# A change to a kernel

A Trainium2 kernel in raw Bass. Each change is traced through the code before it is run; then its result is given, and at the end why.

## The inputs

The reference program's inputs, by name, type and shape:

~~~text
L0_attn_x: float32 [32, 512, 256]
L0_attn_Wq: float32 [256, 256]
L0_attn_bq: float32 [256]
L0_attn_Wk: float32 [256, 256]
L0_attn_bk: float32 [256]
L0_attn_Wv: float32 [256, 256]
L0_attn_bv: float32 [256]
L0_attn_Wo: float32 [256, 256]
L0_attn_bo: float32 [256]
L0_ffn_ln_gamma: float32 [256]
L0_ffn_ln_beta: float32 [256]
L0_ffn_fc1_q: int32 [256, 1024]
L0_ffn_fc1_scales: float32 [2, 1024]
L0_ffn_fc1_bias: float32 [1024]
L0_ffn_fc2_q: int32 [1024, 256]
L0_ffn_fc2_scales: float32 [8, 256]
L0_ffn_fc2_bias: float32 [256]
~~~

## The kernel

This version passes the check below. Parts that the changes do not touch are left out, as marked.

~~~python
from contextlib import ExitStack
import concourse.bass as bass
from concourse import mybir
import numpy as np
F32 = mybir.dt.float32
F32R = mybir.dt.float32r
I32 = mybir.dt.int32
ALU = mybir.AluOpType
ACT = mybir.ActivationFunctionType
P = 128
EPS = 1e-5
class Event:
    def __init__(self, sem, per, step=1, early=0):
        self.sem, self.per, self.step, self.early = sem, per, step, early
    def done(self, instruction):
        return instruction.then_inc(self.sem, self.step)
    def value(self, batch, k):
        return (batch + self.early) * (self.per * self.step) + (k + 1) * self.step
class Waiter:
    def __init__(self, engine, i):
        self.engine, self.i, self.known = engine, i, {}
    def alone(self, event, shift=0, k=None):
        self.need(event, shift, k)
        self.engine.sem_inc(self.idle, 1)
    def need(self, event, shift=0, k=None):
        k = event.per - 1 if k is None else k
        if self.known.get((id(event), shift), -1) >= k:
            return
        self.known[(id(event), shift)] = k
        value = event.value(self.i + shift, k)
        if not isinstance(value, int) or value > 0:
            self.engine.wait_ge(event.sem, value)
def build(nc, x, wq_t, bq, wk_t, bk, wv_t, bv, wo_t, bo, gamma, beta, q1, sc1, b1, q2, sc2, b2, out):
    B, S, D = x.shape
    F = q1.shape[1]
    HEADS = 16
    HD = D // HEADS
    C = S // P
    T = D // P
    HT = HEADS // T
    FT = F // P
    HALF = P // 2
    U = C * T
# ... lines 44 to 47 left out
    SLOTS = 4
# ... lines 49 to 51 left out
    with ExitStack() as ctx:
        def sb(name, shape, dtype=F32):
            return ctx.enter_context(nc.sbuf_tensor(name, shape, dtype))
        def bank(name):
            return ctx.enter_context(nc.psum_tensor(name, [P, 512], F32))
        def sem(name):
# ... lines 58 to 60 left out
        w1_q = sb("w1_q", [P, T, F], F32R)
        w2_hi, w2_lo = sb("w2_hi", [P, FT, D], F32R), sb("w2_lo", [P, FT, D], F32R)
# ... lines 63 to 66 left out
        ones = sb("ones", [P, 1])
        table_warm = sb("table_warm", [P, 1])
# ... lines 69 to 72 left out
        scale_1 = sb("scale_1", [P, T, FT])
        bias_1 = sb("bias_1", [P, FT])
        beta_w1 = sb("beta_w1", [P, T, FT])
        bias_1in = sb("bias_1in", [P, FT])
        gamma_c, beta_c, bv_c = sb("gamma_c", [P, T]), sb("beta_c", [P, T]), sb("bv_c", [P, T])
# ... lines 78 to 81 left out
        x_hat = sb("x_hat", [P, C, D])
# ... lines 83 to 85 left out
        qk = sb("qk", [P, T, S])
        rden_tok = sb("rden_tok", [P, T, C, HT])
        k_stack, q_stack = sb("k_stack", [ROWS, T, PAIRS, S], F32R), sb("q_stack", [ROWS, T, PAIRS, 2, S], F32R)
        k_tok = sb("k_tok", [P, C, D])
        v_pad = sb("v_pad", [P, C, HT * T // 2, 4, HD])
        probs = [sb(f"probs{n}", [P, HT, P]) for n in range(2)]
        state = sb("state", [P, 3, P])
        gt_hi, gt_lo = sb("gt_hi", [P, T, S], F32R), sb("gt_lo", [P, T, S], F32R)
        x1 = sb("x1", [P, C, D])
        hn2 = x_hat
        res = sb("res", [P, C, D])
        silu_f = sb("silu_f", [P, SLOTS, S])
        k_hi, k_lo = (silu_f[:, n * T:(n + 1) * T, :] for n in range(2))
        q_hi, q_lo = (tile_[:, :, :].rearrange("p h q -> p (h q)").rearrange("p (t s) -> p t s", t=T) for tile_ in probs)
        s_hi, s_lo = sb("s_hi", [P, FT, S], F32R), sb("s_lo", [P, FT, S], F32R)
        stats1, stats2 = sb("stats1", [P, C, 6]), sb("stats2", [P, C, 6])
# ... lines 102 to 135 stand in the diff
            return BORROWED[use] if use in BORROWED else ring[RING[use]]
        def ev(name, per, **more):
            return Event(sem(name), per, **more)
# ... lines 139 to 143 left out
        xhat = ev("xhat", 1)
        e_xb = ev("e_xb", 1)
        xt_pe, xt_h, xt_l = ev("xt_pe", T), ev("xt_h", T), ev("xt_l", T)
        qk_pe, qk_exp, qk_clip, phi = ev("qk_pe", 2 * T), ev("qk_exp", 2 * T), ev("qk_clip", 2 * T), ev("phi", 2 * T)
        v_pe, v_sb = ev("v_pe", C // 2), ev("v_sb", C)
        kt_pe, kt_sb = ev("kt_pe", C // 2), ev("kt_sb", C // 2)
        kcum, qkcum = ev("kcum", T), ev("qkcum", T)
# ... lines 151 to 164 left out
        upd_pe, snap = ev("upd_pe", T * (C - 1)), ev("snap", T * (C - 1))
        av_pe = ev("av_pe", U)
        den_pe, rden, rspread, rb_pe, rb_sb = ev("den_pe", 1), ev("rden", 1), ev("rspread", 1), ev("rb_pe", T), ev("rb_sb", T)
# ... lines 168 to 178 stand in the diff
        silu, sh, sl = ev("silu", FT, **F_), ev("sh", FT, **F_), ev("sl", FT, **F_)
        z_pe, e_out = ev("z_pe", C // 2, **F_), ev("e_out", C // 2, **F_)
        store = ev("store", 2, step=16, **F_)
        Waiter.idle = sem("idle")
        p_const, p_bias, p_dma = sem("p_const"), sem("p_bias"), sem("p_dma")
        p_zero, p_late = sem("p_zero"), sem("p_late")
# ... lines 185 to 191 stand in the diff
        def batch_shift(use):
            return -1 if use in FFN_USES else 1 if use in NEXT_USES else 0
        def free_bank(w, use, present):
# ... lines 195 to 208 stand in the diff
                return
            n = USES.index(use)
            m = n - 1
            while m > n - 1 - len(USES):
                earlier = m < 0
                other = USES[m % len(USES)]
                shift = batch_shift(other) - earlier
                exists = other in present or (earlier and not (isinstance(w.i, int) and w.i + shift >= B))
                exists = exists and not (isinstance(w.i, int) and w.i + shift < 0)
                if RING[other] == RING[use] and exists:
                    event, k = LAST_READ[other]
                    w.need(event, shift, k)
                    return
                m -= 1
# ... lines 223 to 229 left out
        def pe_projection(e, w, n, m, s, present):
# ... lines 231 to 234 left out
            cols = slice(m * P, (m + 1) * P)
# ... lines 236 to 245 left out
        def pe_transposes(e, w, src, t, use, present, event, chunk_ready=None):
            free_bank(w, use, present)
            for c in range(C):
                if chunk_ready:
# ... lines 250 to 256 stand in the diff
                w.need(xhat, 1)
                for t in range(T):
                    pe_transposes(e, w, x_hat, t, f"xt{t}", present, xt_pe)
            def ffn_in():
                for t in range(T):
                    pe_transposes(e, w, hn2, t, f"ht{t}", present, ht_pe, lambda c: w.need(e_hn2, -1, c))
            def fc1(j):
                if not Fn:
                    return
# ... lines 266 to 275 stand in the diff
                w.need(sh, -1)
                w.need(sl, -1)
# ... lines 278 to 285 left out
            def fc2_group(j):
# ... lines 287 to 291 left out
                for c in range(C):
# ... lines 293 to 295 left out
                    e.matmul(z, s_hi[:, j, toks], w2_hi[:, j, :], start=(j == 0 and h == 0), stop=False,
                             skip_group_check=True)
                    e.matmul(z, s_hi[:, j, toks], w2_lo[:, j, :], start=False, stop=False, skip_group_check=True)
                    last = e.matmul(z, s_lo[:, j, toks], w2_hi[:, j, :], start=False, stop=(j == FT - 1),
                                    skip_group_check=True)
                    if j == FT - 1 and h:
                        z_pe.done(last)
            def k_transposes(n):
                w.need(phi, 0, 2)
                free_bank(w, f"kt{n}", present)
                for h in range(2):
                    for t in range(T):
                        c = 2 * n + h
                        last = e.transpose(ring_bank(f"kt{n}")[:, (h * T + t) * P:(h * T + t + 1) * P],
                                           phi_k[:, t, c * P:(c + 1) * P], ident[:, :])
# ... lines 311 to 323 stand in the diff
                        need_masked(w, u - 1, r)
                    for n in range(2):
                        pair = 2 * r + n
                        last = e.matmul(sc[r][:, 2 * n * P:2 * (n + 1) * P], k_stack[:, t, pair, toks],
                                        q_stack[:, t, pair, :, toks], start=True, stop=True)
                sc_pe.done(last)
# ... lines 330 to 336 left out
            def update_state(u):
                t, c = divmod(u, C)
                if c == C - 1:
                    return
# ... lines 341 to 352 stand in the diff
                    need_masked(w, u, r)
# ... lines 354 to 359 stand in the diff
                            num[t][32 * pair:32 * pair + 32, c * P:(c + 1) * P],
                            v_pad[:, c, t * HT // 2 + pair, 2 * odd:2 * odd + 2, :],
                            probs[u % 2][:, 2 * pair + odd, :],
# ... lines 363 to 370 stand in the diff
                                        start=(t == 0 and c == 0), stop=True, skip_group_check=True)
                den_pe.done(last)
# ... lines 373 to 379 left out
            def project_kq(m):
                if N:
                    w.need(xt_l, 1)
                    pe_projection(e, w, "k", m, 1, present)
                    pe_projection(e, w, "q", m, 1, present)
            def project_v(n):
                if A:
# ... lines 387 to 410 stand in the diff
                scores(1)
                update_state(1)
# ... lines 413 to 425 left out
            if preparation:
                preparation()
            project_kq(0)
            if A:
# ... lines 430 to 435 stand in the diff
                w.need(at_l)
                for n in range(2):
# ... lines 438 to 443 stand in the diff
            w.need(sc_pe, 0, u)
            if u >= 2:
# ... lines 446 to 448 left out
            masked[r].done(e.tensor_tensor(
                half_probs(u, r), sc[r][:, :].rearrange("p (h q) -> p h q", h=HV),
# ... lines 451 to 456 stand in the diff
            w.alone(ln1_st, s)
            for c in range(C):
                last = e.bn_aggr(mv1[:, c, :], stats1[:, c, :])
            ln1_mv.done(last)
            w.need(ln1_mv, s)
            ln1_ve.done(e.tensor_scalar(ve1[:, :], mv1[:, :, 1], EPS, None, ALU.add))
        def ve_x_hat(e, w, s, c):
            w.need(ln1_r, s)
            w.need(xt_pe, s - 1)
            last = e.tensor_scalar(x_hat[:, c, :], x_in[:, c, :], mv1[:, c, 0:1], rstd1[:, c:c + 1],
                                   ALU.subtract, ALU.mult)
            if c == C - 1:
                xhat.done(last)
# ... lines 470 to 476 stand in the diff
                w.need(qk_exp, s, n)
                w.need(av_pe, s - 1, m * C + C - 1)
# ... lines 479 to 497 left out
            def ffn_scaled(j):
                w.need(f_pe, -1, T * j)
                if j >= SLOTS:
# ... lines 501 to 507 stand in the diff
                    return
                if not A and j + 1 < FT:
                    ffn_scaled(j + 1)
# ... lines 511 to 517 stand in the diff
                    for t in range(T):
                        w.need(q_out[t], 0)
                for r in range(1 if u in POOL_MASKS else 2):
                    mask_half(e, w, u, r)
            def snapshot(u):
# ... lines 523 to 531 left out
                    w.need(av_pe, -1)
# ... lines 533 to 539 stand in the diff
                attn.done(e.tensor_tensor(qk[:, t, :], num[t][:, :], qk[:, t, :], ALU.mult))
            def final(n):
                w.need(z_pe, -1, n)
                w.need(e_res, -1)
                w.need(store, -2)
                cs = slice(2 * n, 2 * n + 2)
# ... lines 546 to 554 stand in the diff
                        out=gt_lo[:, t, :], in0=ring_bank(f"ht{t}")[:, :], scalar=gamma_c[:, t:t + 1],
                        in1=gt_hi[:, t, :].bitcast(F32), op0=ALU.mult, op1=ALU.subtract))
            if N:
                for c in range(C):
                    ve_x_hat(e, w, 1, c)
# ... lines 560 to 572 stand in the diff
                mask(1)
                snapshot(1)
            for u in range(2, U):
                if u < 7:
                    ffn_sum(u + 1)
                if A:
                    mask(u)
# ... lines 580 to 585 stand in the diff
            if A:
                ve_lo(e, w, qk[:, 0, :], gt_hi, gt_lo, 0, at_h, 0, at_l)
            if preparation[1]:
# ... lines 589 to 604 left out
            if Fn:
                final(0)
            if N:
# ... lines 608 to 613 stand in the diff
                    e_x1.done(e.tensor_tensor(x1[:, cs, :], ring_bank(f"wo{n}")[:, :].rearrange("p (c d) -> p c d", c=2),
                                              xb[:, cs, :], ALU.add))
                w.need(e_x1)
# ... lines 617 to 620 left out
                for c in range(C):
                    last = e.bn_aggr(mv2[:, c, :], stats2[:, c, :])
                ln2_mv.done(last)
# ... lines 624 to 640 stand in the diff
                event.done(e.activation(hi[:, t, :], ring_bank(use)[:, :], ACT.Copy))
            def ffn_scaled(j):
                if not (Fn and A):
# ... lines 644 to 649 left out
                f_a.done(e.activation(silu_f[:, j % SLOTS, :], ring_bank(f"f{j}a")[:, :], ACT.Identity,
                                      bias=bias_1[:, j:j + 1], scale=scale_1[:, 0, j:j + 1]))
            def ffn_silu(j):
                if not Fn:
                    return
                slot = silu_f[:, j % SLOTS, :]
# ... lines 656 to 668 left out
            def exponentials(t, s):
                for n in (2 * t, 2 * t + 1):
# ... lines 671 to 678 left out
                    qk_clip.done(e.activation(part, qk_bank(is_q, m)[:, :], ACT.Relu,
# ... lines 680 to 733 stand in the diff
                    w.need(rb_pe, 0, t)
                    rb_sb.done(e.activation(qk[:, t, :], ring_bank(f"rb{t}")[:, :], ACT.Copy))
# ... lines 736 to 752 left out
            def attention_hi(t):
                if A:
                    w.need(attn, 0, t)
                    w.need(f_pe, -1)
                    at_h.done(e.activation(gt_hi[:, t, :], qk[:, t, :], ACT.Copy))
# ... lines 758 to 763 stand in the diff
            if N:
# ... lines 765 to 771 left out
        def po_norm(e, w, s):
# ... lines 773 to 779 stand in the diff
                    return
# ... lines 781 to 788 stand in the diff
                if A and j in POOL_MASKS:
                    w.need(copied, 0, POOL_MASKS.index(j))
                    po_masked.done(e.tensor_tensor(half_probs(j, 1), half_probs(j, 1),
                                                   causal[:, None, :].to_broadcast([P, HV, P]), ALU.mult))
                if A and j == FT - 2:
                    w.need(x_again, 0)
                    e_xb.done(e.tensor_tensor(xb[:, :, :], xb[:, :, :], bias_o[:, None, :].to_broadcast([P, C, D]), ALU.add))
                ffn_lo(j)
            if Fn:
                w.need(res_m, -1)
                e_res.done(e.tensor_tensor(res[:, :, :], res[:, :, :], bias_2[:, None, :].to_broadcast([P, C, D]), ALU.add))
            if N:
                for t in range(T):
                    w.need(kcum, 1, t)
                    w.need(phi, 1, 2 * t + 1)
                    qkcum.done(e.tensor_tensor(qk[:, t, :], qk[:, t, :], phi_q[:, t, :], ALU.mult))
            if A:
                w.need(ln2_ve, 0)
# ... lines 807 to 812 stand in the diff
        def sp_load_again(e, w, s, batch):
            w.need(e_x1, s - 1)
            x_again.done(e.dma_start(xb[:, :, :], x_v[batch]))
        def sp_stack(e, w, t, s):
            w.need(e_kl, s, t)
            for n, part in enumerate((k_hi, k_lo)):
                e.dma_start(k_rows[t, n], part[:, t, :]).then_inc(k_out[t].sem, 16)
            w.need(e_ql, s, t)
            for n, part in enumerate((q_hi, q_lo)):
                e.dma_start(q_rows[t, n], part[:, t, :]).then_inc(q_out[t].sem, 16)
            w.need(k_out[t], s)
            for n, part in enumerate((0, 1, 0)):
                e.dma_start(k_stack[2 * HD * n:2 * HD * (n + 1), t, :, :].bitcast(F32),
                            k_rows[t, part].rearrange("(g r) n -> r g n", g=PAIRS)).then_inc(k_in[t].sem, 16)
            w.need(q_out[t], s)
            for n, part in enumerate((0, 0, 1)):
                for odd in range(2):
                    first = HD * (2 * n + odd)
                    e.dma_start(q_stack[first:first + HD, t, :, odd, :].bitcast(F32),
                                q_rows[t, part].rearrange("(g a r) n -> a r g n", g=PAIRS, a=2)[odd])\
                        .then_inc(q_in[t].sem, 16)
        def sp_iteration(e, i, A, Fn, N, N2, preparation=None):
# ... lines 835 to 848 left out
            if N:
                sp_load_again(e, w, 1, i + 1)
# ... lines 851 to 869 stand in the diff
        def per_feature(ap):
# ... lines 871 to 874 left out
        def _(e):
            e.dma_start(x_in[:, :, :], x_v[0]).then_inc(load.sem, 16)
            src = {"q": wq_t, "k": wk_t, "v": wv_t, "o": wo_t}
            for n in WORDER:
                e.dma_start(stage_of(n), src[n].rearrange("(t p) n -> p t n", p=P)).then_inc(p_wdma[n], 16)
# ... lines 880 to 893 stand in the diff
            sp_iteration(e, -1, False, False, True, True, lambda: e.wait_ge(p_v, V_W1))
# ... lines 895 to 900 stand in the diff
                sp_iteration(e, i, True, True, True, True)
            sp_iteration(e, B - 2, True, True, True, False)
            sp_iteration(e, B - 1, True, True, False, False)
            sp_iteration(e, B, False, True, False, False)
            e.wait_ge(store.sem, store.value(B - 1, 1))
        @block.scalar
        def _(e):
            with nc.allow_non_contiguous_dma("small bias vectors, a feature per partition"):
                for dst, src in ((bias_qk[:, 0, :], bq), (bias_qk[:, 1, :], bk)):
                    e.dma_start(dst, per_feature(src)).then_inc(p_bias, 16)
                for dst, src in ((bv_c[:, :], bv), (beta_c[:, :], beta), (gamma_c[:, :], gamma)):
                    e.dma_start(dst, per_feature(src)).then_inc(p_dma, 16)
            e.wait_ge(p_const, 5)
            e.activation(table_warm[:, 0:1], ones[:, 0:1], ACT.Exp)
# ... lines 915 to 928 stand in the diff
                e.memset(tile_[:], value).then_inc(p_const, 1)
            e.memset(ones[:, :], 1.0).then_inc(p_const, 1)
            e.memset(minus_half[:, :, :], -0.5).then_inc(p_const, 1)
            e.wait_ge(p_const, 6)
            n = 6
            def select(ap, compare, base, pattern, mult, fill):
                nonlocal n
                e.affine_select(out=ap, in_=ap, compare_op=compare, fill=fill, base=base, pattern=pattern,
                                channel_multiplier=mult).then_inc(p_const, 1)
                n += 1
                e.wait_ge(p_const, n)
# ... lines 940 to 943 left out
            select(head_one[:, :], ALU.is_ge, 0, [[-HD, HT]], 1, 0.0)
            select(head_one[:, :], ALU.is_ge, HD - 1, [[HD, HT]], -1, 0.0)
# ... lines 946 to 956 stand in the diff
            def weights_lo(names):
                for n in names:
                    e.wait_ge(p_split_a, WORDER.index(n) + 1)
                    e.tensor_tensor(w_lo[n][:, :, :], stage_of(n), w_hi[n][:, :, :].bitcast(F32), ALU.subtract)\
                        .then_inc(p_split_v, 1)
            def projections():
                weights_lo("kq")
                e.wait_ge(p_bias, 16 * 2)
# ... lines 965 to 989 stand in the diff
                e.tensor_tensor(bias_1[:, :], beta_w1[:, 0, :], bias_1in[:, :], ALU.add).then_inc(p_v, 1)
            def weights_2_lo():
                for n in range(2):
                    e.wait_ge(p_split_a, len(WORDER) + 1 + n)
# ... lines 994 to 1019 stand in the diff
           L0_ffn_fc2_q, L0_ffn_fc2_scales, L0_ffn_fc2_bias):
# ... lines 1021 to 1037 left out
~~~

## The check

Each version is built for the chip and then run in the instruction-level simulator with its race detector on. The run must end, and the outputs must be finite and agree with the reference within bounds. A version can fail by a data race, a semaphore race, a deadlock, NaN or inf, wrong values, a read of memory that it has not written, or a refusal by the build. The simulator fills memory that was never written with NaN and refuses most reads of bytes that still belong to an earlier tile.

## Change 1, to the kernel above

~~~diff
--- before.py
+++ after.py
@@ -102,34 +102,36 @@
         mv1, mv2 = sb("mv1", [P, C, 2]), sb("mv2", [P, C, 2])
         ve1, rstd1 = sb("ve1", [P, C]), sb("rstd1", [P, C])
         ln2_in, ln2_rstd = sb("ln2_in", [P, 2, C]), sb("ln2_rstd", [P, 2, C])
-        res_mul, res_add = sb("res_mul", [P, C]), sb("res_add", [P, C])
+        res_mul, res_add, hn2_add = (sb(n, [P, C]) for n in ("res_mul", "res_add", "hn2_add"))
         stage_qkvo = {n: t for n, t in zip("qkvo", (phi_q, phi_k, k_tok[:, 0:T, :], k_tok[:, T:2 * T, :]))}
         def flat(ap):
             return ap.rearrange("p a n -> p (a n)")
         def by_group(ap):
             return ap.rearrange("p (g n) -> p g n", n=D)
         w1_i = [flat(tile_[:, :, :]).bitcast(I32) for tile_ in (res, xb)]
-        w2_i = [by_group(v_pad[:, 2 * n:2 * n + 2, :, :, :].rearrange("p c r a x -> p (c r a x)")).bitcast(I32) for n in range(2)]
-        sc2_b = [x_hat, x1]
-        w2_f = [res, x1]
+        w2_i = [by_group(flat(silu_f[:, 2 * n:2 * n + 2, :])).bitcast(I32) for n in range(2)]
+        w2_f = sc2_b = [res, x1]
         k_rows, q_rows = (nc.dram_tensor(f"{n}_rows", [T, 2, P, S], F32, kind="Internal").ap() for n in "kq")
         num = [bank(f"num{t}") for t in range(T)]
         state_acc = bank("state_acc")
         sc = [bank(f"sc{r}") for r in range(2)]
         ring = [bank(f"ring{n}") for n in range(3)]
-        RING = {"v1": 1, "ht0": 2, "ht1": 1, "f1a": 0, "f1b": 2, "f2a": 1, "f2b": 0, "f3a": 2, "f3b": 1, "rb0": 0,
+        RING = {"ht0": 0, "v1": 2, "kt1": 1, "f1a": 0, "f1b": 2, "f2a": 1, "f2b": 0, "f3a": 2, "f3b": 1, "rb0": 0,
                 "f4a": 2, "f4b": 1, "f5a": 0, "f5b": 2, "rb1": 1, "f6a": 0, "f6b": 2, "f7a": 1, "f7b": 0,
-                "xt0": 2, "xt1": 1, "k0": 0, "q0": 1, "z0": 2, "wo0": 1, "z1": 0}
+                "xt0": 2, "xt1": 1, "k0": 0, "q0": 1, "z0": 0, "wo0": 2, "z1": 1}
         USES = list(RING)
         NEXT_USES = {"xt0", "xt1", "k0", "q0"}
-        BORROWED = {"v0": state_acc, "kt0": sc[0], "kt1": sc[1], "f0a": num[0], "f0b": num[1], "wo1": num[0]}
+        BORROWED = {"v0": state_acc, "kt0": state_acc, "ht1": num[0], "f0a": num[0], "f0b": num[1], "wo1": num[0]}
         FFN_USES = {"ht0", "ht1", "z0", "z1"} | {f"f{j}{ab}" for j in range(FT) for ab in "ab"}
         def qk_bank(is_q, m):
             return sc[is_q] if m else ring_bank("kq"[is_q] + "0")
-        DEN = slice(T * P, T * P + U * HT)
+        DEN = slice(0, U * HT)
         def den_acc(t, c):
-            n = T * P + (t * C + c) * HT
-            return state_acc[:, n:n + HT]
+            n = (t * C + c) * HT
+            return num[1][:, n:n + HT]
+        TAIL = ((num[0], num[1]), (state_acc, ring[0]), (ring[1], ring[2]))
+        def ffn_bank(j, t, A):
+            return ring_bank(f"f{j}{'ab'[t]}") if A else TAIL[j % 3][t]
         def z_bank(n, A):
             return ring_bank(f"z{n}") if A else sc[n]
         def ring_bank(use):
@@ -168,11 +170,11 @@
         attn, at_h, at_l = ev("attn", T), ev("at_h", T), ev("at_l", T)
         wo_pe, e_x1 = ev("wo_pe", C // 2), ev("e_x1", C // 2)
         ln2_st, ln2_mv, ln2_ve, ln2_r = ev("ln2_st", 1), ev("ln2_mv", 1), ev("ln2_ve", 1), ev("ln2_r", 1)
-        res_c = ev("res_c", 1)
+        res_c, ln2_b = ev("res_c", 1), ev("ln2_b", 1)
         x_again = ev("x_again", 1, step=16)
         e_hn2 = ev("e_hn2", C)
         F_ = dict(early=1)
-        res_m, e_res = ev("res_m", 2, **F_), ev("e_res", 1, **F_)
+        res_m, e_res = ev("res_m", 1, **F_), ev("e_res", 1, **F_)
         ht_pe, ht_h, ht_l = ev("ht_pe", T, **F_), ev("ht_h", T, **F_), ev("ht_l", T, **F_)
         f_pe = ev("f_pe", T * FT, **F_)
         f_a, f_b = ev("f_a", FT, **F_), ev("f_b", FT, **F_)
@@ -185,7 +187,7 @@
         p_wdma = {n: sem(f"p_wdma_{n}") for n in ("k", "q", "v", "o", "1", "2")}
         p_split_a, p_split_v, p_v, p_pe = sem("p_split_a"), sem("p_split_v"), sem("p_v"), sem("p_pe")
         LAST_READ = {
-            "v1": (v_sb, 3), "ht0": (ht_l, 0), "ht1": (ht_l, 1), "rb0": (rb_sb, 0),
+            "ht0": (ht_l, 0), "v1": (v_sb, 3), "kt1": (kt_sb, 1), "rb0": (rb_sb, 0),
             "rb1": (rb_sb, 1), "z0": (e_out, 0), "z1": (e_out, 1), "wo0": (e_x1, 0),
             "xt0": (xt_l, 0), "xt1": (xt_l, 1), "k0": (phi, 0), "q0": (phi, 1),
         } | {f"f{j}{ab}": ((f_a, f_b)["ab".index(ab)], j) for j in range(FT) for ab in "ab"}
@@ -195,14 +197,20 @@
             if use == "v0":
                 w.need(snap, -1)
                 return
-            if use in ("kt0", "kt1"):
-                w.need(phi, 0, 2 + int(use[-1]))
+            if use == "kt0":
+                w.need(v_sb, 0, 1)
+                return
+            if use == "ht1":
+                w.need(e_x1, -1, 1)
                 return
             if use == "f0a":
-                w.need(e_x1, -1, 1)
+                w.need(ht_l, -1, 1)
                 return
             if use == "f0b":
-                w.need(attn, -1, 1)
+                if "rb0" in present:
+                    w.need(rden, 0)
+                else:
+                    w.need(attn, -1, 1)
                 return
             if use == "wo1":
                 w.need(attn, 0, 0)
@@ -250,7 +258,7 @@
                     chunk_ready(c)
                 last = e.transpose(ring_bank(use)[:, c * P:(c + 1) * P], src[:, c, t * P:(t + 1) * P], ident[:, :])
             event.done(last)
-        def pe_iteration(e, i, A, Fn, N, preparation=None):
+        def pe_iteration(e, i, A, Fn, N, N2, preparation=None, bias_products=None):
             w = Waiter(e, i)
             present = {u for u in USES if (Fn if u in FFN_USES else N if u in NEXT_USES else A)}
             def x_transposes():
@@ -266,10 +274,17 @@
                 w.need(ht_l, -1)
                 cols = slice(j * P, (j + 1) * P)
                 for t in range(T):
-                    use = f"f{j}{'ab'[t]}"
-                    free_bank(w, use, present)
-                    e.matmul(ring_bank(use)[:, :], w1_q[:, t, cols], gt_hi[:, t, :], start=True, stop=False)
-                    f_pe.done(e.matmul(ring_bank(use)[:, :], w1_q[:, t, cols], gt_lo[:, t, :], start=False, stop=True))
+                    if A or j == 0:
+                        free_bank(w, f"f{j}{'ab'[t]}", present)
+                    elif j == 1:
+                        w.need(snap, -1)
+                    elif j == 2:
+                        w.need(e_out, -2)
+                    else:
+                        w.need(f_b, -1, j - 3)
+                    bank_ = ffn_bank(j, t, A)
+                    e.matmul(bank_[:, :], w1_q[:, t, cols], gt_hi[:, t, :], start=True, stop=False)
+                    f_pe.done(e.matmul(bank_[:, :], w1_q[:, t, cols], gt_lo[:, t, :], start=False, stop=True))
             def fc2(c):
                 if not Fn:
                     return
@@ -311,13 +326,13 @@
                 kt_pe.done(last)
             def scores(u):
                 t, c = divmod(u, C)
-                if u == 0:
-                    w.need(kt_sb, 0)
                 if c == 0:
                     w.need(k_in[t], 0)
                     w.need(q_in[t], 0)
                 toks = slice(c * P, (c + 1) * P)
                 for r in range(2):
+                    if u == 0:
+                        w.need(phi, 0, 2 + r)
                     if r and u - 1 in POOL_MASKS:
                         w.need(copied, 0, POOL_MASKS.index(u - 1))
                     elif u:
@@ -341,12 +356,11 @@
                 n = t * (C - 1) + c
                 w.need(kt_sb, 0, c // 2)
                 w.need(v_sb, 0, max(c, 1))
-                w.need(rden, 0)
                 if n:
                     w.need(snap, 0, n - 1)
                 upd_pe.done(e.matmul(state_acc[:, t * P:(t + 1) * P], k_tok[:, c, t * P:(t + 1) * P],
                                      v_pad[:, c, t * HT // 2:(t + 1) * HT // 2, 0:4:3, :],
-                                     start=False, stop=True, skip_group_check=True))
+                                     start=(c == 0), stop=True, skip_group_check=True))
             def values(u):
                 t, c = divmod(u, C)
                 for r in range(2):
@@ -354,6 +368,8 @@
                 w.need(v_sb, 0, c)
                 if c == 0 and Fn:
                     w.need(f_b, -1, 0)
+                if u == C:
+                    w.need(rden, 0)
                 for odd in range(2):
                     for pair in range(HT // 2):
                         last = e.matmul(
@@ -363,8 +379,9 @@
                             start=(c == 0 and odd == 0), stop=(odd == 1), skip_group_check=True)
                 av_pe.done(last)
             def denominators():
-                w.need(v_sb, 0, 1)
-                w.need(qkcum, 0)
+                w.need(qkcum, 1)
+                if A:
+                    w.need(attn, 0)
                 for t in range(T):
                     for c in range(C):
                         last = e.matmul(den_acc(t, c), qk[:, t, c * P:(c + 1) * P], head_one[:, :],
@@ -387,24 +404,23 @@
                     w.need(xt_l)
                     pe_tokens(e, w, "v", (xt_hi, xt_lo), f"v{n}", present, v_pe)
             project_v(0)
+            if Fn:
+                ffn_in()
             project_v(1)
             if A:
+                scores(0)
                 k_transposes(0)
                 k_transposes(1)
-            if Fn:
-                ffn_in()
-            if A:
-                denominators()
             fc1(0)
             fc1(1)
             if not A and Fn:
+                fc1(2)
                 for j in range(FT):
-                    if j + 2 < FT:
-                        fc1(j + 2)
+                    if j + 3 < FT:
+                        fc1(j + 3)
                     fc2_group(j)
                 return
             if A:
-                scores(0)
                 update_state(0)
             fc1(2)
             if A:
@@ -430,6 +446,8 @@
                 from_state(U - 1)
                 values(U - 1)
             project_kq(1)
+            if bias_products:
+                bias_products()
             fc2(0)
             fc2(1)
             if A:
@@ -438,6 +456,8 @@
                     pe_tokens(e, w, "o", (gt_hi, gt_lo), f"wo{n}", present, wo_pe)
             fc2(2)
             fc2(3)
+            if N:
+                denominators()
         def half_probs(u, r):
             return probs[u % 2][:, r * HV:(r + 1) * HV, :]
         def mask_half(e, w, u, r):
@@ -451,6 +471,7 @@
                 causal[:, None, :].to_broadcast([P, HV, P]), ALU.mult))
         def ve_norm_x(e, w, s):
             w.need(load, s)
+            w.need(xhat, s - 1)
             for c in range(C):
                 last = e.bn_stats(stats1[:, c, :], x_in[:, c, :])
             ln1_st.done(last)
@@ -470,7 +491,7 @@
         def ve_lo(e, w, bank_, hi, lo, t, hi_event, shift, event):
             w.need(hi_event, shift, t)
             event.done(e.tensor_tensor(lo[:, t, :], bank_, hi[:, t, :].bitcast(F32), ALU.subtract))
-        def ve_iteration(e, i, A, Fn, N, preparation=(None, None)):
+        def ve_iteration(e, i, A, Fn, N, N2, preparation=(None, None, None)):
             w = Waiter(e, i)
             def features(n, s):
                 m, is_q = n // 2, n % 2
@@ -501,7 +522,7 @@
                     w.need(sl, -1, j - SLOTS)
                 else:
                     w.need(sl, -2)
-                f_a.done(e.tensor_scalar(silu_f[:, j % SLOTS, :], ring_bank(f"f{j}a")[:, :], scale_1[:, 0, j:j + 1],
+                f_a.done(e.tensor_scalar(silu_f[:, j % SLOTS, :], ffn_bank(j, 0, A)[:, :], scale_1[:, 0, j:j + 1],
                                          bias_1[:, j:j + 1], ALU.mult, ALU.add))
             def ffn_sum(j):
                 if not Fn:
@@ -511,7 +532,7 @@
                 w.need(f_a, -1, j)
                 w.need(f_pe, -1, T * j + 1)
                 slot = silu_f[:, j % SLOTS, :]
-                f_b.done(e.scalar_tensor_tensor(out=slot, in0=ring_bank(f"f{j}b")[:, :], scalar=scale_1[:, 1, j:j + 1],
+                f_b.done(e.scalar_tensor_tensor(out=slot, in0=ffn_bank(j, 1, A)[:, :], scalar=scale_1[:, 1, j:j + 1],
                                                 in1=slot, op0=ALU.mult, op1=ALU.add))
             def mask(u):
                 if u == 0:
@@ -533,7 +554,7 @@
                 snap.done(e.tensor_tensor(state[:, n % 3, :], state_acc[:, t * P:(t + 1) * P], head_ones[:, :], ALU.mult))
             def reciprocals():
                 w.need(den_pe, 0)
-                rden.done(e.reciprocal(rden_tok[:, :, :, :], state_acc[:, DEN].rearrange("p (t c h) -> p t c h", t=T, c=C)))
+                rden.done(e.reciprocal(rden_tok[:, :, :, :], num[1][:, DEN].rearrange("p (t c h) -> p t c h", t=T, c=C)))
             def attention(t):
                 w.need(rb_sb, 0, t)
                 w.need(av_pe, 0, t * C + C - 1)
@@ -546,9 +567,15 @@
                 e_out.done(e.scalar_tensor_tensor(
                     out=clip[:, n, :], in0=z_bank(n, A)[:, :], scalar=0.5,
                     in1=res[:, cs, :].rearrange("p c d -> p (c d)"), op0=ALU.mult, op1=ALU.add))
-            if N:
-                ve_norm_x(e, w, 1)
+            if A:
+                reciprocals()
             if Fn:
+                w.need(res_c, -1)
+                w.need(e_out, -2)
+                for c in range(C):
+                    last = e.tensor_scalar(res[:, c, :], x1[:, c, :], res_mul[:, c:c + 1], res_add[:, c:c + 1],
+                                           ALU.mult, ALU.add)
+                res_m.done(last)
                 for t in range(T):
                     w.need(ht_h, -1, t)
                     ht_l.done(e.scalar_tensor_tensor(
@@ -560,13 +587,12 @@
             if preparation[0]:
                 preparation[0]()
             if A:
-                reciprocals()
+                mask(0)
             if Fn and not A:
                 ffn_scaled(0)
             ffn_sum(0)
             ffn_sum(1)
             if A:
-                mask(0)
                 snapshot(0)
             ffn_sum(2)
             if A:
@@ -580,6 +606,8 @@
                     snapshot(u)
                     if u == 5:
                         attention(0)
+                        if preparation[2]:
+                            preparation[2]()
                 if N and u == 6:
                     for t in range(T):
                         ve_lo(e, w, ring_bank(f"xt{t}")[:, :], xt_hi, xt_lo, t, xt_h, 1, xt_l)
@@ -608,6 +636,7 @@
                 cumulate(1, 1)
             if A:
                 w.need(e_xb)
+                w.need(res_m, -1)
                 for n in range(2):
                     w.need(wo_pe, 0, n)
                     cs = slice(2 * n, 2 * n + 2)
@@ -624,17 +653,18 @@
                 w.need(ln2_mv, 0)
                 e.tensor_scalar(ln2_in[:, 0, :], mv2[:, :, 1], EPS, None, ALU.add)
                 ln2_ve.done(e.tensor_scalar(ln2_in[:, 1, :], mv2[:, :, 1], 1.0 + EPS, EPS * EPS, ALU.mult, ALU.add))
+            if N2:
+                ve_norm_x(e, w, 2)
+            if A:
                 w.need(ln2_r, 0)
-                w.need(ht_pe, -1)
-                for c in range(C):
-                    e_hn2.done(e.tensor_scalar(hn2[:, c, :], x1[:, c, :], mv2[:, c, 0:1], ln2_rstd[:, 1, c:c + 1],
-                                               ALU.subtract, ALU.mult))
+                ln2_b.done(e.scalar_tensor_tensor(out=hn2_add[:, :], in0=mv2[:, :, 0], scalar=-1.0, in1=ln2_rstd[:, 1, :],
+                                                  op0=ALU.mult, op1=ALU.mult))
                 e.tensor_scalar(res_mul[:, :], ln2_rstd[:, 0, :], 1.0, None, ALU.add)
                 res_c.done(e.scalar_tensor_tensor(out=res_add[:, :], in0=mv2[:, :, 0], scalar=-1.0, in1=ln2_rstd[:, 0, :],
                                                   op0=ALU.mult, op1=ALU.mult))
             if Fn:
                 final(1)
-        def ac_iteration(e, i, A, Fn, N):
+        def ac_iteration(e, i, A, Fn, N, N2, preparation=None):
             w = Waiter(e, i)
             def transposed_hi(use, t, pe_event, hi, shift, event):
                 w.need(pe_event, shift, t)
@@ -680,54 +710,45 @@
                                               bias=bias_qkm[:, 1 - is_q, m:m + 1], scale=-1.0))
                     w.need(qk_clip, s, n)
                     qk_exp.done(e.activation(part, part, ACT.Exp, scale=-1.0))
-            def residual(n):
-                if Fn:
-                    w.need(res_c, -1)
-                    w.need(e_out, -2, n)
-                    for c in (2 * n, 2 * n + 1):
-                        last = e.activation(res[:, c, :], x1[:, c, :], ACT.Identity, bias=res_add[:, c:c + 1],
-                                            scale=res_mul[:, c:c + 1])
-                    res_m.done(last)
-            if Fn:
-                e.activation(table_warm[:, 0:1], ones[:, 0:1], ACT.Silu)
-            if A:
-                residual(0)
-            for c in range(C):
-                if A:
-                    w.need(v_pe, 0, c // 2)
+            def values_out(n):
+                for c in (2 * n, 2 * n + 1):
+                    w.need(v_pe, 0, n)
                     if c == 0:
                         w.need(av_pe, -1)
                     h = c % 2
                     v_sb.done(e.activation(
                         v_pad[:, c, :, 0:4:3, :],
-                        ring_bank(f"v{c // 2}")[:, h * D:(h + 1) * D].rearrange("p (r a x) -> p r a x", a=2, x=HD),
+                        ring_bank(f"v{n}")[:, h * D:(h + 1) * D].rearrange("p (r a x) -> p r a x", a=2, x=HD),
                         ACT.Copy))
-                if A and c == 1:
-                    residual(1)
-            if A:
+            if Fn:
+                e.activation(table_warm[:, 0:1], ones[:, 0:1], ACT.Silu)
+                w.need(ln2_b, -1)
+                for c in range(C):
+                    e_hn2.done(e.activation(hn2[:, c, :], x1[:, c, :], ACT.Identity, bias=hn2_add[:, c:c + 1],
+                                            scale=ln2_rstd[:, 1, c:c + 1]))
+            if A:
+                values_out(0)
+            if Fn:
+                for t in range(T):
+                    w.need(wo_pe, -1)
+                    w.need(ht_pe, -1, t)
+                    ht_h.done(e.activation(gt_hi[:, t, :], ring_bank(f"ht{t}")[:, :], ACT.Copy,
+                                           scale=gamma_c[:, t:t + 1]))
+            if A:
+                w.need(rden, 0)
+                rspread.done(e.activation(qk[:, :, :].rearrange("p t (c h x) -> p (t c h) x", c=C, x=HD),
+                                          rden_tok[:, :, :, :].rearrange("p t c h -> p (t c h)")[:, :, None]
+                                          .to_broadcast([P, U * HT, HD]), ACT.Copy))
+                values_out(1)
                 for n in range(2):
                     w.need(kt_pe, 0, n)
                     w.need(upd_pe, -1)
                     kt_sb.done(e.activation(k_tok[:, 2 * n:2 * n + 2, :],
                                             ring_bank(f"kt{n}")[:, :].rearrange("p (c d) -> p c d", c=2), ACT.Copy))
-            if Fn:
-                for t in range(T):
-                    w.need(wo_pe, -1)
-                    w.need(ht_pe, -1, t)
-                    ht_h.done(e.activation(gt_hi[:, t, :], ring_bank(f"ht{t}")[:, :], ACT.Copy,
-                                           scale=gamma_c[:, t:t + 1]))
-            if not A:
-                residual(0)
-                residual(1)
             ffn_scaled(0)
             ffn_scaled(1)
             ffn_silu(0)
             ffn_scaled(2)
-            if A:
-                w.need(rden, 0)
-                rspread.done(e.activation(qk[:, :, :].rearrange("p t (c h x) -> p (t c h) x", c=C, x=HD),
-                                          rden_tok[:, :, :, :].rearrange("p t c h -> p (t c h)")[:, :, None]
-                                          .to_broadcast([P, U * HT, HD]), ACT.Copy))
             ffn_silu(1)
             def reciprocals_out(t):
                 if A:
@@ -758,6 +779,8 @@
             attention_hi(0)
             ffn_silu(FT - 2)
             ffn_silu(FT - 1)
+            if preparation:
+                preparation()
             if N:
                 e.activation(table_warm[:, 0:1], ones[:, 0:1], ACT.Exp)
                 exponentials(0, 1)
@@ -773,7 +796,7 @@
             w.need(ln1_ve, s)
             w.need(xhat, s - 1)
             ln1_r.done(e.tensor_tensor(rstd1[:, :], ve1[:, :], minus_half[:, 0, :], ALU.pow))
-        def po_iteration(e, i, A, Fn, N):
+        def po_iteration(e, i, A, Fn, N, N2):
             w = Waiter(e, i)
             def ffn_lo(j):
                 if not Fn:
@@ -781,8 +804,6 @@
                 w.need(sh, -1, j)
                 w.need(z_pe, -2)
                 sl.done(e.tensor_tensor(s_lo[:, j, :], silu_f[:, j % SLOTS, :], s_hi[:, j, :].bitcast(F32), ALU.subtract))
-            if N:
-                po_norm(e, w, 1)
             ffn_lo(0)
             ffn_lo(1)
             for j in range(2, FT):
@@ -807,6 +828,8 @@
                 w.need(e_hn2, -1)
                 w.need(res_c, -1)
                 ln2_r.done(e.tensor_tensor(ln2_rstd[:, :, :], ln2_in[:, :, :], minus_half[:, :, :], ALU.pow))
+            if N2:
+                po_norm(e, w, 2)
         def sp_load(e, w, s, batch):
             w.need(xhat, s - 1)
             load.done(e.dma_start(x_in[:, :, :], x_v[batch]))
@@ -851,19 +874,20 @@
             if Fn:
                 sp_store(1)
         def run(e, iteration, ffn_preparation=None, **first):
-            iteration(e, 0, True, False, True, **first)
+            iteration(e, 0, True, False, True, True, **first)
             if ffn_preparation:
                 ffn_preparation()
-            with e.Fori(1, B - 1) as i:
-                iteration(e, i, True, True, True)
-            iteration(e, B - 1, True, True, False)
-            iteration(e, B, False, True, False)
+            with e.Fori(1, B - 2) as i:
+                iteration(e, i, True, True, True, True)
+            iteration(e, B - 2, True, True, True, False)
+            iteration(e, B - 1, True, True, False, False)
+            iteration(e, B, False, True, False, False)
         def early(e, *events):
             for v in events:
                 e.sem_inc(v.sem, v.per * v.step)
         block = ctx.enter_context(nc.Block())
         WORDER = "kqvo"
-        V_BIAS_O, V_W1, V_W2, V_BIAS_2 = 3, 4, 5, 6
+        V_W1, V_BIAS_O, V_BETA, V_W2, V_BIAS_2 = 3, 4, 5, 6, 7
         CONSTS = 6 + 6 + 1 + 1
         def stage_of(n):
             return stage_qkvo[n][:, 0:T, 0:D]
@@ -880,14 +904,6 @@
             e.dma_start(bias_o[:, :], on_all(bo)).then_inc(p_dma, 16)
             for t in range(T):
                 e.dma_start(w1_i[t], q1[t * P:(t + 1) * P, :]).then_inc(p_wdma["1"], 16)
-            for n in (1, 0):
-                e.dma_start(w2_i[n], q2[n * F // 2:(n + 1) * F // 2, :].rearrange("(g p) n -> p g n", p=P))\
-                    .then_inc(p_wdma["2"], 16)
-                if n == 0:
-                    e.wait_ge(xt_pe.sem, xt_pe.value(0, T - 1))
-                e.dma_start(sc2_b[n][:, :, :],
-                            sc2[n * FT // 2:(n + 1) * FT // 2, :].rearrange("(a g) n -> a g n", a=1)
-                            .to_broadcast([P, FT // 2, D])).then_inc(p_wdma["2"], 16)
             early(e, store)
             e.wait_ge(p_const, CONSTS - 1)
             e.wait_ge(p_zero, 1)
@@ -895,6 +911,12 @@
             with nc.allow_non_contiguous_dma("small vectors of the FFN, a feature per partition"):
                 for dst, src in ((bias_1in[:, :], b1), *((scale_1[:, t, :], sc1[t]) for t in range(T))):
                     e.dma_start(dst, per_feature(src)).then_inc(p_late, 16)
+            for n in range(2):
+                e.dma_start(w2_i[n], q2[n * F // 2:(n + 1) * F // 2, :].rearrange("(g p) n -> p g n", p=P))\
+                    .then_inc(p_wdma["2"], 16)
+                e.dma_start(sc2_b[n][:, :, :],
+                            sc2[n * FT // 2:(n + 1) * FT // 2, :].rearrange("(a g) n -> a g n", a=1)
+                            .to_broadcast([P, FT // 2, D])).then_inc(p_wdma["2"], 16)
             e.dma_start(bias_2[:, :], on_all(b2)).then_inc(p_late, 16)
             sp_iteration(e, 0, True, False, True, True)
             with e.Fori(1, B - 2) as i:
@@ -915,14 +937,16 @@
             for n in WORDER:
                 e.wait_ge(p_wdma[n], 16)
                 e.activation(w_hi[n][:, :, :], stage_of(n), ACT.Copy).then_inc(p_split_a, 1)
-            early(e, ht_h, silu, sh, f_a, res_m)
+            early(e, ht_h, silu, sh, f_a)
             e.wait_ge(p_v, 2)
-            ac_iteration(e, -1, False, False, True)
+            ac_iteration(e, -1, False, False, True, True)
             e.wait_ge(p_const, CONSTS)
-            e.wait_ge(p_v, V_W2)
-            for n in range(2):
-                e.activation(w2_hi[:, n * FT // 2:(n + 1) * FT // 2, :], w2_f[n][:, :, :], ACT.Copy).then_inc(p_split_a, 1)
-            run(e, ac_iteration)
+            def weights_2_hi():
+                e.wait_ge(p_v, V_W2)
+                for n in range(2):
+                    e.activation(w2_hi[:, n * FT // 2:(n + 1) * FT // 2, :], w2_f[n][:, :, :], ACT.Copy)\
+                        .then_inc(p_split_a, 1)
+            run(e, ac_iteration, preparation=weights_2_hi)
         @block.gpsimd
         def _(e):
             for tile_, value in ((ident, 0.0), (head_ones, 1.0), (causal, 1.0), (head_one, 1.0)):
@@ -946,11 +970,10 @@
             select(causal[:, :], ALU.is_ge, 0, [[1, P]], -1, 0.0)
             e.memset(q_stack[:, 0, :, :, :].bitcast(F32), 0.0).then_inc(p_const, 1)
             early(e, e_res, sl)
-            def zero_values():
-                e.wait_ge(p_v, V_W2)
-                e.memset(v_pad[:, :, :, :, :], 0.0).then_inc(p_const, 1)
-            po_iteration(e, -1, False, False, True)
-            zero_values()
+            po_norm(e, Waiter(e, -1), 1)
+            e.wait_ge(xhat.sem, xhat.value(0, 0))
+            e.memset(v_pad[:, :, :, :, :], 0.0).then_inc(p_const, 1)
+            po_iteration(e, -1, False, False, True, True)
             run(e, po_iteration, lambda: e.wait_ge(p_v, V_BIAS_2))
         @block.vector
         def _(e):
@@ -965,25 +988,31 @@
                 e.tensor_scalar(bias_qk1[:, :, :], bias_qk[:, :, :], 1.0, None, ALU.add).then_inc(p_v, 1)
                 e.tensor_scalar(bias_qkm[:, :, :], bias_qk[:, :, :], -1.0, None, ALU.mult).then_inc(p_v, 1)
             e.memset(q_stack[:, 1, :, :, :].bitcast(F32), 0.0).then_inc(p_zero, 1)
-            early(e, ht_l, f_b, e_out)
-            ve_iteration(e, -1, False, False, True, (projections, lambda: weights_lo("vo")))
+            early(e, ht_l, f_b, e_out, res_m)
+            ve_norm_x(e, Waiter(e, -1), 1)
+            def weights_1():
+                weights_lo("vo")
+                e.wait_ge(p_wdma["1"], 16 * T)
+                for t in range(T):
+                    last = e.tensor_scalar(w1_q[:, t, :], w1_i[t], -128.0, None, ALU.add)
+                last.then_inc(p_v, 1)
+            def weights_2():
+                e.wait_ge(p_wdma["2"], 16 * 4)
+                for n in range(2):
+                    last = e.scalar_tensor_tensor(out=w2_f[n][:, :, :], in0=w2_i[n], scalar=-128.0,
+                                                  in1=sc2_b[n][:, :, :], op0=ALU.add, op1=ALU.mult)
+                last.then_inc(p_v, 1)
+            ve_iteration(e, -1, False, False, True, True, (projections, weights_1, None))
             e.wait_ge(p_pe, 1)
             e.tensor_tensor(bias_o[:, :], num[0][:, 0:D], bias_o[:, :], ALU.add).then_inc(p_v, 1)
-            e.wait_ge(p_wdma["1"], 16 * T)
-            for t in range(T):
-                last = e.tensor_scalar(w1_q[:, t, :], w1_i[t], -128.0, None, ALU.add)
-            last.then_inc(p_v, 1)
-            e.wait_ge(p_wdma["2"], 16 * 4)
-            e.wait_ge(p_v, V_W1)
-            for n in range(2):
-                last = e.scalar_tensor_tensor(out=w2_f[n][:, :, :], in0=w2_i[n], scalar=-128.0, in1=sc2_b[n][:, :, :], op0=ALU.add, op1=ALU.mult)
-            last.then_inc(p_v, 1)
+            e.wait_ge(p_pe, 2)
+            e.tensor_scalar(beta_w1[:, :, :], num[0][:, D:D + T * FT].rearrange("p (t j) -> p t j", t=T), 1.0, None,
+                            ALU.mult).then_inc(p_v, 1)
             def ffn_preparation():
                 e.wait_ge(p_late, 16 * 4)
                 e.tensor_scalar(bias_2[:, :], bias_2[:, :], 0.5, None, ALU.mult).then_inc(p_v, 1)
-                e.wait_ge(p_pe, 2)
-                e.tensor_tensor(beta_w1[:, :, :], num[1][:, 0:T * FT].rearrange("p (t j) -> p t j", t=T), scale_1[:, :, :],
-                                ALU.mult).then_inc(p_v, 1)
+                e.wait_ge(p_v, V_BETA)
+                e.tensor_tensor(beta_w1[:, :, :], beta_w1[:, :, :], scale_1[:, :, :], ALU.mult).then_inc(p_v, 1)
                 e.wait_ge(p_v, V_BIAS_2 + 1)
                 e.tensor_tensor(beta_w1[:, 0, :], beta_w1[:, 0, :], beta_w1[:, 1, :], ALU.add).then_inc(p_v, 1)
                 e.wait_ge(p_v, V_BIAS_2 + 2)
@@ -994,26 +1023,28 @@
                     rows = slice(n * FT // 2, (n + 1) * FT // 2)
                     last = e.tensor_tensor(w2_lo[:, rows, :], w2_f[n][:, :, :], w2_hi[:, rows, :].bitcast(F32), ALU.subtract)
                 last.then_inc(p_split_v, 1)
-            run(e, ve_iteration, ffn_preparation, preparation=(None, weights_2_lo))
+                e.wait_ge(p_split_v, len(WORDER) + 1)
+            run(e, ve_iteration, ffn_preparation, preparation=(None, weights_2_lo, weights_2))
         @block.tensor
         def _(e):
             e.wait_ge(p_const, 7)
             early(e, ht_pe, f_pe, z_pe)
-            pe_iteration(e, -1, False, False, True, lambda: e.wait_ge(p_split_v, 2))
-            e.wait_ge(p_dma, 16 * 4)
-            for t in range(T):
-                last = e.matmul(num[0][:, 0:D], bv_c[:, t:t + 1].to_broadcast([P, P]), stage_of("o")[:, t, :],
-                                start=(t == 0), stop=(t == T - 1))
-            last.then_inc(p_pe, 1)
-            e.wait_ge(p_split_v, len(WORDER))
-            def ffn_preparation():
+            def bias_products():
+                e.wait_ge(p_dma, 16 * 4)
+                for t in range(T):
+                    last = e.matmul(num[0][:, 0:D], bv_c[:, t:t + 1].to_broadcast([P, P]), stage_of("o")[:, t, :],
+                                    start=(t == 0), stop=(t == T - 1))
+                last.then_inc(p_pe, 1)
                 e.wait_ge(p_v, V_W1)
                 for t in range(T):
                     for j in range(FT):
-                        last = e.matmul(num[1][:, t * FT + j:t * FT + j + 1], w1_q[:, t, j * P:(j + 1) * P].bitcast(F32),
+                        n = D + t * FT + j
+                        last = e.matmul(num[0][:, n:n + 1], w1_q[:, t, j * P:(j + 1) * P].bitcast(F32),
                                         beta_c[:, t:t + 1], start=True, stop=True)
                 last.then_inc(p_pe, 1)
-            run(e, pe_iteration, ffn_preparation)
+            pe_iteration(e, -1, False, False, True, True, lambda: e.wait_ge(p_split_v, 2), bias_products)
+            e.wait_ge(p_split_v, len(WORDER))
+            run(e, pe_iteration)
 _INS = ["x", "wq_t", "bq", "wk_t", "bk", "wv_t", "bv", "wo_t", "bo", "gamma", "beta", "q1", "sc1", "b1", "q2", "sc2", "b2"]
 def kernel(L0_attn_x, L0_attn_Wq, L0_attn_bq, L0_attn_Wk, L0_attn_bk, L0_attn_Wv, L0_attn_bv, L0_attn_Wo, L0_attn_bo,
            L0_ffn_ln_gamma, L0_ffn_ln_beta, L0_ffn_fc1_q, L0_ffn_fc1_scales, L0_ffn_fc1_bias,
~~~

### Trace

1. Hunks in order.
- Allocation: hn2_add is new. w2_i moves from v_pad to silu_f; sc2_b and w2_f become res and x1.
- Banks: RING and BORROWED are renumbered, with ht1 in num[0] and kt0 in state_acc. Denominators move from state_acc to num[1], and TAIL and ffn_bank are added.
- Events: ln2_b is new, and res_m counts 1.
- free_bank and LAST_READ follow the new banks.
- PE: fc1 waits are split, update_state starts at c == 0, and denominators run at the end for the next batch.
- DVE: reciprocals come first, the residual moves in, and ve_norm_x runs two batches ahead.
- ACT: hn2 moves in, and values_out is split.
- Pool: po_norm goes to the end.
- Preparation: p_v is renumbered, w2 is loaded later, and bias_products writes only num[0].

2. Sizes. The code uses `num[0][:, 0:D]` plus T*FT columns in a 512-column bank. U = C*T with `u < 7` and `POOL_MASKS` gated by FT, and two `T` halves of a D-wide `v` chunk pair fill a bank (`h * D`), so D = 256 and T = 2. HT is then 8. C = 4 follows from the two-chunk banks with v_sb index 3, and U = 8.

3. Do the denominators collide in num[1]? They take columns 0 to U*HT = 64. They are written at the end of iteration i after `w.need(attn, 0)`, the last DVE read of num[1]. In i+1, f0b waits `w.need(rden, 0)`, and values(4) waits rden as well as f_b 0. The no-attention tail waits attn, and no denominators were issued before it because N is false at B-1. The order holds.

4. Does the start flag in state_acc damage anything? By the Trainium skill's PSUM page, first_mm clears bits over the whole bank and leaves data. At u = 0 it clears; u = 1, 2 add in columns 0-127. At u = 4 it clears again, when n = 3 waits snap 2, so the t = 0 sum is finished and read. v0 waits snap of the previous batch, kt0 waits v_sb 1, and update 0 waits kt_sb 0. For c = 2, kt_sb 1 is waited. This closes.

5. Ring trips, middle iteration. ht0 in ring 0 looks back past z1 (1) and wo0 (2) to z0 and needs e_out of batch i-2, index 0. v1 in ring 2 looks back to wo0: e_x1 of i-1, index 0. kt1 in ring 1 looks back to z1: e_out index 1. f1a in ring 0 needs ht_l 0; f1b in ring 2 needs v_sb 3; f2a in ring 1 needs kt_sb 1. Each names the latest reader.

In the tail, j = 1 takes state_acc and ring 0 after snap, with ring 0's ht0 covered by the ht_l wait. j = 2 takes rings 1 and 2 after e_out -2, and ring 2's wo0 reader is covered through ht1's e_x1 index 1. j = 3 reuses num after f_b 0.

6. Can the start of an iteration deadlock? PE does v0, ht0, ht1, v1, scores(0), kt0, kt1. ACT does hn2, v_sb 0-1, ht_h, rden, rspread, v_sb 2-3, kt_sb. rden comes from DVE's first instruction, and its den_pe was issued in the previous PE iteration. DVE's residual waits res_c from the previous iteration and e_out -2. No cycle appears.

7. hn2 and x1. ACT writes hn2 into x_hat after ln2_b; the earlier xt_pe was already awaited by ACT in the prior iteration's transposed_hi. DVE overwrites x1 only after res_m -1 and wo_pe, which lies behind ht_pe and hence e_hn2. hn2_add is written before `ln2_b`, which ACT awaits.

8. LN1 two ahead. The first trip is `ve_norm_x(e, Waiter(e, -1), 1)`: load value for batch 0 is 16, and xhat for batch -1 is 0, so it is skipped. Later trips wait xhat s-1 before replacing mv1. Pool's po_norm has the same guard. Runs -1 and 0, then 1 to B-3, have N2 true; B-2 and after do not. The last norm is for batch B-1.

9. p_v counts. DVE increments: projections reach 2, weights_1 gives 3, bias_o 4, beta_w1 5, weights_2 6, bias_2 7. These match V_W1 3, V_BIAS_O 4, V_BETA 5, V_W2 6, V_BIAS_2 7. p_late reaches 64 from four transfers.

10. The w2 staging. SP issues w2_i after its iteration -1, whose sp_stack has awaited k_out and q_out, so silu_f's k parts are already out. weights_2 runs at u = 5 of iteration 0; ACT's split precedes its exponentials and DVE's low part precedes the x1 write. xb's reload waits V_W1. No overlap is found.

11. bias_products, by hand. PE group one writes `num[0][:, 0:D]`, and its last matmul sets p_pe to 1. PE then runs `e.wait_ge(p_v, V_W1)`, that is p_v >= 3, and writes `num[0][:, n:n + 1]` with n from 256.

DVE, after ve_iteration(-1), runs `e.wait_ge(p_pe, 1)` and reads `num[0][:, 0:D]`; only that read's completion makes p_v 4. Question: does anything put PE's second group after this read, or before it? p_v = 3 comes from weights_1, inside ve_iteration and so ahead of the read; it leaves the read outstanding. The read waits p_pe 1, not 2; the wait for 2 comes on the following line. Neither direction is ordered.

12. Does it matter, with disjoint columns? Both accesses cover 128 partitions of one 2 KiB bank. The Trainium skill's PSUM page says a TensorE write and a VectorE read on the same bank and quadrant collide even at disjoint columns, and asks for guarding by bank. The replaced code wrote the second product to num[1], a different bank, so its lack of this wait was harmless; here it is not.

PE issues sixteen small matmuls right after p_v 3, while DVE still has the rest of its iteration. On many schedules the write may finish first, yet nothing enforces that.

13. Remaining: values(0) of iteration 0 rewrites num[0] after masked, which DVE produces after both num[0] reads. Pool's e_xb reads bias_o after `copied`, reached through scores that need earlier DVE masks. Both close.

14. Weighing: the bank, event and stage moves close. The one open place is num[0] in the preamble, where TensorE's beta product and VectorE's bias_o read share a bank with no order. The race detector is forecast to report it there; if it judges only overlapping bytes, the version would pass.

Verdict before the run: it fails with a data race (chance of passing: 27 in 100).

### Result

The version failed with a data race.

~~~text
PsumBankConflict: PSUM bank conflict (core 0): DVE READ(num0) and the earlier PE WRITE(num0) both use PSUM bank 0, partitions 0-31, and nothing orders them: the earlier instruction is PE instruction #50 and engine DVE is only synchronized with PE instructions through #34.
Prior Instruction I-2031 :  PE Matmult out=[dt.float32@num0_set+271:[[512, 128], [1, 1]]] in=[dt.float32@beta_c_set+1:[[2, 128], [1, 1]], dt.float32@w1_q_set+1920:[[2048, 128], [1, 128]]] start_tensor_calc=True stop_tensor_calc=True tile_size=(128, 128) tile_position=(0, 0)  update:S[p_pe]++1
Current Instruction I-1250 : DVE TensorTensor wait:S[p_pe]>=1 out=[dt.float32@bias_o_set:[[256, 128], [1, 256]]] in=[dt.float32@num0_set:[[512, 128], [1, 256]], dt.float32@bias_o_set:[[256, 128], [1, 256]]] op=AluOpType.add  update:S[p_v]++1
~~~

## Trying a fix

Steps 11 and 12 found this. PE #50 is the beta product at num0 column 271, the last of sixteen after #34. DVE's I-1250 waits only for `p_pe` 1. It must wait for 2, which needs only `p_v` 3 from earlier DVE work.

~~~diff
--- before.py
+++ after.py
@@ -1004,7 +1004,6 @@
                 last.then_inc(p_v, 1)
             ve_iteration(e, -1, False, False, True, True, (projections, weights_1, None))
-            e.wait_ge(p_pe, 1)
+            e.wait_ge(p_pe, 2)
             e.tensor_tensor(bias_o[:, :], num[0][:, 0:D], bias_o[:, :], ALU.add).then_inc(p_v, 1)
-            e.wait_ge(p_pe, 2)
             e.tensor_scalar(beta_w1[:, :, :], num[0][:, D:D + T * FT].rearrange("p (t j) -> p t j", t=T), 1.0, None,
                             ALU.mult).then_inc(p_v, 1)
~~~

Both DVE reads of num[0] now follow the second `p_pe` increment, so neither product can still be writing the bank. The beta products wait for `p_v` 3, which `weights_1` gives before this DVE wait, so no cycle forms. Counts stay 2 for `p_pe` and 4, 5 for `p_v`, and no bank or storage is added. The remaining risk is a second fault in the many other moves of banks and stages, hidden because the run stopped in the preamble. Chance of passing: 80 in 100.

The patched version passed the check.

The pass confirms that DVE's wait for `p_pe` 2 orders the reported pair; the patched version was not run on a chip. The patch cures the fault and keeps the change. It gives up any start of the bias_o read before the beta products finish. The try's "needs only `p_v` 3 from earlier DVE work" is too narrow: PE also needs `p_split_v` 2 and xt_l, which DVE gives earlier too, and `p_dma` 64, which the DMAs on the ACT and SP queues give. No cycle forms. The printed code shows no second place to mend.

## Why change 1 failed

The rule is that a TensorE write and a VectorE read of one PSUM bank and quadrant need an order, disjoint columns included; the Trainium skill's PSUM page gives it. Before the change V_BIAS_O was 3 and V_W1 was 4, so PE's wait for V_W1 passed only after the bias_o read, and the second product went to num[1] besides. By that page, a chip run whose timing overlaps the two would raise an error and mostly return wrong data (not run).

The trace in hindsight. The trace's forecast was right, and steps 11 and 12 decided it by the real cause. Step 12 is right that the replaced code did no harm without this wait, but it gives only the separate bank num[1] as the reason. That code also had the order through its p_v values. Moving the w1 conversion into `weights_1`, ahead of the bias_o read, with V_W1 now 3, removed the order.

The recounted ring trips, p_v values 3 to 7, 64 denominator columns and N2 ranges agree with the code, and the patched version passed with them. Step 14's doubt is settled: between two engines in PSUM, the checker judges by bank and partitions, not by bytes. Steps 10 and 13 rest partly on left-out lines, among them the bodies of sp_iteration and of the `copied` producer.

To carry over. When a change moves a second matmul group into a bank that another engine reads, and renumbers the counter it waits on, check that the awaited value lies after that read, or that the read waits for the second group's last matmul. Judge by bank and quadrant, as the PSUM page does, not by columns.
